# A change to a kernel

A Trainium2 kernel in raw Bass. Each change is traced through the code before it is run; then its result is given, and at the end why.

## The inputs

From the reference program:

~~~python
kernel_name = 'mk_cond_resid_d4_seqx_r2_8cd747'
~~~

The reference program's inputs, by name, type and shape:

~~~text
x: float32 [8, 512, 512]
cond_1024: float32 [8, 512]
mask_Bx1x1xS_ff0: float32 [8, 1, 1, 512]
L0_cond_w_W: float32 [1024, 1024]
L0_cond_w_b: float32 [1024]
L0_cond_wx_W: float32 [512, 512]
L0_cond_wx_b: float32 [512]
L0_cond_wh_W: float32 [512, 512]
L0_cond_wh_b: float32 [512]
L1_cond_Wx: float32 [512, 512]
L1_cond_Wh: float32 [512, 512]
L1_cond_b: float32 [512]
L2_cond_Wx: float32 [512, 512]
L2_cond_Wh: float32 [512, 512]
L2_cond_b: float32 [512]
L3_cond_c_attn_w: float32 [512, 1536]
L3_cond_c_attn_b: float32 [1536]
L3_cond_c_proj_w: float32 [512, 512]
L3_cond_c_proj_b: float32 [512]
L3_cond_uk_w: float32 [512, 512]
L3_cond_uk_b: float32 [512]
L3_cond_uv_w: float32 [512, 512]
L3_cond_uv_b: float32 [512]
~~~

## The kernel

This version passes the check below. Parts that the changes do not touch are left out, as marked.

~~~python
from contextlib import ExitStack
import concourse.bass as bass
from concourse import mybir
F32 = mybir.dt.float32
ALU = mybir.AluOpType
ACT = mybir.ActivationFunctionType
AX = mybir.AxisListType
P = 128
B, T, D = 8, 512, 512
KC = D // P
CH = 16
NCH = T // CH
N = CH * B
# ... lines 14 to 19 left out
BIAS_AT = {}
# ... lines 21 to 34 left out
def plan(m):
# ... lines 36 to 38 left out
    chunk_ops = [[] for _ in range(CH)]
    if m < NCH - 1:
        chunk_ops[0].append(("stage", 0, m + 1))
    at = 1
    for layer, c in ((1, m - 1), (2, m - 3)):
        if 0 <= c < NCH:
            chunk_ops[at].append(("add", layer - 1, c))
            chunk_ops[at + 1].append(("stage", layer, c))
        at += 2
    if 0 <= m - 5 < NCH:
        chunk_ops[at].append(("add", 2, m - 5))
# ... lines 50 to 66 left out
def scan_block(nc, mem, sems, plans, steps, S, first, i):
    s = sems
    X, stage, h0, h12, xw0, xw12 = mem.X, mem.stage, mem.h0, mem.h12, mem.xw0, mem.xw12
    def counts(per_step):
        out = [0]
        for u, t in steps:
            out.append(out[-1] + per_step(u, t))
# ... lines 74 to 80 left out
    for u, t in steps:
        for kind, layer, c in plans[u]["chunk_ops"][t]:
            q += 1
            if kind == "stage":
# ... lines 85 to 94 left out
    with nc.Block(no_gpsimd_drain=True) as block:
        @block.tensor
        def _(pe):
            def main0(n, u, t):
# ... lines 99 to 101 left out
                for k in range(KC):
                    for j in range(KC):
                        mm = pe.matmul(mem.ps0[32 * j:32 * j + B, 0:G0 // KC * P],
                                       h0[:, us, k, ts, :], mem.wh0[:, k, j, :],
                                       start=(k == 0), stop=(k == KC - 1))
                mm.then_inc(s.main0_done, 1)
            def main12(n, u, t, ks):
# ... lines 109 to 111 left out
                for k in ks:
                    for l in plans[u]["scan12"]:
                        for j in range(2):
                            at = 32 * (2 * l + j)
                            mm = pe.matmul(mem.ps12[at:at + B, 0:2 * P],
# ... lines 117 to 119 left out
                if ks[-1] == KC - 1:
                    mm.then_inc(s.main12_done, 1)
            fill = 0
            for n, (u, t) in enumerate(steps):
# ... lines 124 to 128 left out
                if p["scan0"]:
                    pe.wait_ge(s.rows0_copied, n0[n] + 1)
                    for g in range(G0 // KC):
                        mm = pe.transpose(mem.tp0[:, g * P:(g + 1) * P],
                                          mem.rows0[:, g * P:(g + 1) * P], mem.ident[:, :])
                    mm.then_inc(s.turned0, 1)
                if p["scan12"]:
                    main12(n, u, t, (2, 3))
                for layer, g in p["fills"][t]:
# ... lines 138 to 141 left out
                    for k in range(KC):
                        mm = pe.matmul(mem.fillps[fill % 2][:, 0:N], w[:, k, g * P:(g + 1) * P],
                                       stage[layer][:, k, :], start=(k == 0), stop=(k == KC - 1))
                    mm.then_inc(s.fill_done, 1)
                    fill += 1
                if p["scan12"]:
                    pe.wait_ge(s.rows12_copied, n12[n] + 1)
                    for g in range(2):
                        mm = pe.transpose(mem.tp12[:, g * P:(g + 1) * P],
                                          mem.rows12[:, g * P:(g + 1) * P], mem.ident[:, :])
                    mm.then_inc(s.turned12, 1)
        @block.scalar
        def _(act):
# ... lines 155 to 161 left out
            for n, (u, t) in enumerate(steps):
# ... lines 163 to 169 left out
                if p["scan0"]:
                    act.wait_ge(s.main0_done, n0[n] + 1)
                    nc.scalar.copy(mem.rows0[:, :], mem.ps0[:, 0:G0 // KC * P]).then_inc(s.rows0_copied, 1)
# ... lines 173 to 178 left out
                if p["scan12"]:
                    act.wait_ge(s.main12_done, n12[n] + 1)
                    nc.scalar.copy(mem.rows12[:, :], mem.ps12[:, 0:2 * P]).then_inc(s.rows12_copied, 1)
# ... lines 182 to 185 left out
        def _(dve):
            kept = [0]
            def pre12(n, u, t):
# ... lines 189 to 191 left out
                nc.vector.tensor_tensor(
# ... lines 193 to 195 left out
                    ALU.add).then_inc(s.pre12, 1)
            def keep_fills(u, t):
                for layer, g in plans[u]["fills"][t]:
                    kept[0] += 1
                    dve.wait_ge(s.fill_done, kept[0])
                    if layer == 0:
                        at = g if g < 2 * KC else g + KC
                        dst = xw0[:, 1 - u, at, :, :]
                        bias = BIAS_AT["w_b"] + g if g < 2 * KC else BIAS_AT["wx_b"] + g - 2 * KC
                    else:
                        dst = xw12[:, 1 - u, layer - 1, g, :, :]
                        bias = BIAS_AT[f"b{layer}"] + g
                    nc.vector.tensor_scalar(
                        dst, mem.fillps[(kept[0] - 1) % 2][:, 0:N].rearrange("p (t b) -> p t b", b=B),
                        mem.biasT[:, bias:bias + 1], None, ALU.add).then_inc(s.fill_kept, 1)
            for n, (u, t) in enumerate(steps):
# ... lines 212 to 219 left out
                if p["scan0"]:
                    dve.wait_ge(s.turned0, n0[n] + 1)
                    nc.vector.tensor_tensor(
                        mem.pre0[:, :, :],
                        mem.tp0[:, 0:G0 // KC * P].rearrange("p (g c) -> p g c", c=32)[:, :, 0:B],
                        xw0[:, u, 0:G0, t, :], ALU.add).then_inc(s.pre0, 1)
                    dve.wait_ge(s.gates0, n0[n] + 1)
                    nc.vector.tensor_tensor(mem.gated0[:, :, :], mem.gates0[:, 0:KC, :],
                                            mem.pre0[:, 2 * KC:G0, :], ALU.mult).then_inc(s.gated0, 1)
                    dve.wait_ge(s.gated0, n0[n] + 1)
                    nc.vector.tensor_tensor(mem.mem0[:, :, :], mem.gated0[:, :, :],
                                            xw0[:, u, G0:XW, t, :], ALU.add).then_inc(s.memory0, 1)
                    dve.wait_ge(s.tanh0, n0[n] + 1)
                    dve.wait_ge(s.blend0, 2 * n0[n] + 2)
                    nc.vector.tensor_tensor(mem.fresh0[:, :, :], mem.keep0[:, :, :],
                                            mem.tanh0[:, :, :], ALU.mult).then_inc(s.fresh0, 1)
                    dve.wait_ge(s.fresh0, n0[n] + 1)
                    nc.vector.tensor_tensor(h0[:, u, :, t, :], mem.fresh0[:, :, :],
                                            mem.held0[:, :, :], ALU.add).then_inc(s.h0_new, 1)
# ... lines 239 to 243 left out
        def _(pool):
            def x_chunk(c):
                if i is None:
                    return X[:, :, :, c * CH:(c + 1) * CH]
                return X[:, :, :, bass.ds(i * (2 * CH) + c * CH, CH)]
            done = 0
            for n, (u, t) in enumerate(steps):
                p = plans[u]
                for kind, layer, c in p["chunk_ops"][t]:
                    if kind == "stage":
# ... lines 254 to 260 left out
                    else:
# ... lines 262 to 267 left out
                        nc.gpsimd.tensor_tensor(x_chunk(c), x_chunk(c),
                                                ring.rearrange("p k t b -> p k b t"),
                                                ALU.add).then_inc(s.chunk_op, 1)
                    done += 1
                if p["scan0"]:
# ... lines 273 to 276 left out
                    nc.gpsimd.tensor_scalar(mem.keep0[:, :, :], mem.gates0[:, KC:2 * KC, :],
                                            -1.0, 1.0, ALU.mult, ALU.add).then_inc(s.blend0, 1)
                    nc.gpsimd.tensor_tensor(mem.held0[:, :, :], mem.gates0[:, KC:2 * KC, :],
                                            h0[:, us, :, ts, :], ALU.mult).then_inc(s.blend0, 1)
def add_last_chunk(nc, mem):
    with nc.Block(no_gpsimd_drain=True) as block:
        @block.gpsimd
        def _(pool):
            last = mem.X[:, :, :, T - CH:T]
            nc.gpsimd.tensor_tensor(last, last,
                                    mem.h12[:, (NCH - 1) % 2, 1, :, :, :].rearrange("p k t b -> p k b t"), ALU.add)
def setup(nc, mem, sems, a):
    s = sems
    NT = T // P
    tiles = [(b, tc) for b in range(B) for tc in range(NT)]
    loads = []
    for k in range(KC):
        rows = slice(k * P, (k + 1) * P)
        hrows = slice(D + k * P, D + (k + 1) * P)
        for g, src in enumerate((a["w_W"][hrows, 0:D], a["w_W"][hrows, D:2 * D], a["wh_W"][rows, :])):
            loads.append((mem.wh0[:, k, :, g * P:(g + 1) * P], src.rearrange("p (j c) -> p j c", c=P)))
        loads.append((mem.wx[0][:, k, 0:2 * D], a["w_W"][rows, :]))
        loads.append((mem.wx[0][:, k, 2 * D:3 * D], a["wx_W"][rows, :]))
    for l in (1, 2):
        loads.append((mem.wx[l][:, :, :], a[f"L{l}_Wx"].rearrange("(k p) n -> p k n", p=P)))
        loads.append((mem.wh12[:, l - 1, :, :], a[f"L{l}_Wh"].rearrange("(k p) n -> p k n", p=P)))
# ... lines 303 to 305 left out
    with nc.Block(no_gpsimd_drain=True) as block:
        @block.sync
        def _(sp):
            sp.dma_start(mem.cond_rows[0:B, :], a["cond"]).then_inc(s.small_in, 16)
            for name, n in BIAS_ROWS:
                at = BIAS_AT[name]
                sp.dma_start(mem.bias_rows[at:at + n, :],
                             a[names[name]].rearrange("(r c) -> r c", c=P)).then_inc(s.small_in, 16)
            for q, (b, tc) in enumerate(tiles):
# ... lines 315 to 319 left out
        def _(act):
            for dst, src in loads:
                act.dma_start(dst, src).then_inc(s.weights_in, 16)
            for q, (b, tc) in enumerate(tiles):
                if q % 2:
                    act.wait_ge(s.x_turned, q + 1)
                    nc.scalar.copy(mem.X[:, :, b, tc * P:(tc + 1) * P],
# ... lines 327 to 329 left out
        def _(pool):
            nc.gpsimd.memset(mem.ident[:, :], 0.0).then_inc(s.ident, 1)
            pool.wait_ge(s.ident, 1)
            nc.gpsimd.affine_select(out=mem.ident[:, :], in_=mem.ident[:, :], compare_op=ALU.not_equal,
                                    fill=1.0, base=0, pattern=[[-1, P]],
                                    channel_multiplier=1).then_inc(s.ident, 1)
# ... lines 336 to 338 left out
            nc.gpsimd.tensor_copy(mem.stage[0][:, :, :].rearrange("p k (t b) -> p k b t", b=B),
                                  mem.X[:, :, :, 0:CH]).then_inc(s.chunk_op, 1)
        @block.tensor
        def _(pe):
            pe.wait_ge(s.ident, 2)
            pe.wait_ge(s.small_in, 16 * (1 + len(BIAS_ROWS)))
            for k in range(KC):
                pe.transpose(mem.fillps[0][:, B * k:B * (k + 1)],
                             mem.cond_rows[0:B, k * P:(k + 1) * P], mem.ident[0:B, 0:B])
            pe.transpose(mem.fillps[1][:, 0:NBIAS], mem.bias_rows[0:NBIAS, :],
                         mem.ident[0:NBIAS, 0:NBIAS]).then_inc(s.small_turned, 1)
            for q in range(len(tiles)):
# ... lines 351 to 353 left out
                for k in range(KC):
                    mm = pe.transpose(mem.xps[q % 2][:, k * P:(k + 1) * P],
                                      mem.xrows[:, q % XR, k * P:(k + 1) * P], mem.ident[:, :])
                mm.then_inc(s.x_turned, 1)
# ... lines 358 to 360 left out
            for f, (layer, g) in enumerate(fills_of(-1)):
                if f >= 2:
                    pe.wait_ge(s.fill_kept, f - 1)
                for k in range(KC):
                    mm = pe.matmul(mem.fillps[f % 2][:, 0:N], mem.wx[0][:, k, g * P:(g + 1) * P],
                                   mem.stage[0][:, k, :], start=(k == 0), stop=(k == KC - 1))
                mm.then_inc(s.fill_done, 1)
        @block.vector
        def _(dve):
# ... lines 370 to 380 left out
            for slot in range(SLOTS):
                for g in range(KC):
                    at = BIAS_AT["wh_b"] + g
                    addend = mem.xw0[:, slot, G0 - KC + g, :, :]
                    nc.vector.tensor_scalar(addend, addend, mem.biasT[:, at:at + 1], None, ALU.add)
            for q, (b, tc) in enumerate(tiles):
                if q % 2 == 0:
                    dve.wait_ge(s.x_turned, q + 1)
                    nc.vector.tensor_copy(mem.X[:, :, b, tc * P:(tc + 1) * P],
                                          mem.xps[q % 2][:, :].rearrange("p (k t) -> p k t", k=KC)).then_inc(s.x_kept0, 1)
            for f, (layer, g) in enumerate(fills_of(-1)):
                dve.wait_ge(s.fill_done, f + 1)
                at = g if g < 2 * KC else g + KC
                bias = BIAS_AT["w_b"] + g if g < 2 * KC else BIAS_AT["wx_b"] + g - 2 * KC
                nc.vector.tensor_scalar(mem.xw0[:, 0, at, :, :],
                                        mem.fillps[f % 2][:, 0:N].rearrange("p (t b) -> p t b", b=B),
                                        mem.biasT[:, bias:bias + 1], None, ALU.add).then_inc(s.fill_kept, 1)
HG = 4
HPG = 4
HD = P // HPG
QC = T // P
# ... lines 402 to 408 stand in the diff
TRI = [0, P, 3 * P, 6 * P, 10 * P]
def attention_setup(nc, mem, sems, a):
    s = sems
    uk_rows, uv_rows = mem.probsT[:, 0, :, :], mem.probsT[:, 1, :, :]
    ukT, uvT = mem.probsT[:, 2, :, :], mem.probsT[:, 3, :, :]
    turns = [(rows, dst, o, k) for rows, dst in ((uk_rows, ukT), (uv_rows, uvT)) for k in range(KC) for o in range(KC)]
    NTURN = len(turns) // KC
    with nc.Block(no_gpsimd_drain=True) as block:
        @block.sync
        def _(sp):
# ... lines 419 to 424 left out
            sp.dma_start(mem.w_qkv[:, :, :], a["qkv_w"].rearrange("(k p) n -> p k n", p=P)).then_inc(s.weights_in, 16)
            sp.dma_start(mem.w_proj[:, :, :], a["proj_w"].rearrange("(k p) n -> p k n", p=P)).then_inc(s.weights_in, 16)
            sp.wait_ge(s.weights_in, 32)
        @block.gpsimd
        def _(pool):
            nc.gpsimd.memset(mem.ones[:, :], 1.0).then_inc(s.ident, 1)
            nc.gpsimd.memset(mem.drop_masked[:, :], 0.0).then_inc(s.zeroed, 1)
            nc.gpsimd.memset(mem.drop_kept[:, :], LOWEST).then_inc(s.zeroed, 1)
            pool.wait_ge(s.zeroed, 2)
            nc.gpsimd.affine_select(out=mem.drop_masked[:, :], in_=mem.drop_masked[:, :],
                                    compare_op=ALU.is_ge, fill=FAR_DOWN, base=0,
                                    pattern=[[-1, P]], channel_multiplier=1).then_inc(s.zeroed, 1)
# ... lines 437 to 442 stand in the diff
        def _(pe):
            pe.wait_ge(s.ident, 1)
            pe.wait_ge(s.small_in, 32)
            for q in range(2):
# ... lines 447 to 452 stand in the diff
                    pe.wait_ge(s.turn_kept, q - 1)
                for r in range(KC):
                    rows, dst, o, k = turns[q * KC + r]
                    mm = pe.transpose(mem.banks[2 + q % 2][:, o * P:(o + 1) * P],
                                      rows[:, o, k * P:(k + 1) * P], mem.ident[:, :])
                mm.then_inc(s.turned, 1)
            pe.wait_ge(s.turn_kept, NTURN)
            for q, wT in enumerate((ukT, uvT)):
                for o in range(KC):
                    for k in range(KC):
                        mm = pe.matmul(mem.banks[4 + q][:, B * o:B * (o + 1)],
                                       wT[:, k, o * P:(o + 1) * P], mem.condT[:, k, :],
                                       start=(k == 0), stop=(k == KC - 1))
            mm.then_inc(s.image_made, 1)
        @block.vector
# ... lines 468 to 475 stand in the diff
            for q in range(NTURN):
                dve.wait_ge(s.turned, q + 1)
                _, dst, _, k = turns[q * KC]
                nc.vector.tensor_copy(dst[:, k, :], mem.banks[2 + q % 2][:, :]).then_inc(s.turn_kept, 1)
            dve.wait_ge(s.image_made, 1)
            dve.wait_ge(s.image_zero, 2)
            for q, (dst, name) in enumerate(((mem.k_image, "uk_b"), (mem.v_image, "uv_b"))):
                for hg in range(HG):
                    for g in range(HPG):
                        rows = slice(HD * g, HD * (g + 1))
                        col = BIAS_AT[name] + hg
                        nc.vector.tensor_scalar(dst[rows, :, hg, g], mem.banks[4 + q][rows, B * hg:B * (hg + 1)],
                                                mem.biasT[rows, col:col + 1], None, ALU.add)
            at = BIAS_AT["qkv_b"]
            nc.vector.tensor_scalar(mem.q_bias[:, :], mem.biasT[:, at:at + HG], HD ** -0.5, None, ALU.mult)
def attention_batch(nc, mem, sems, a, out, b):
    s = sems
    units = [(hg, qc) for hg in range(HG) for qc in range(QC)]
    at_start = [("k", 0), ("q", 0), ("image", 0)]
# ... lines 495 to 504 stand in the diff
    def group_ended(i):
        v = i - LAG
        return units[v][0] if 0 <= v < UNITS and units[v][1] == QC - 1 else None
    with nc.Block(no_gpsimd_drain=True) as block:
        @block.sync
        def _(sp):
            sp.dma_start(mem.mask_row[0:1, :], a["mask"][bass.ds(b, 1), :]).then_inc(s.small_in, 16)
            for tc in range(QC):
                sp.wait_ge(s.out_rows, tc + 1)
                sp.dma_start(out[bass.ds(b, 1), tc * P:(tc + 1) * P, :].rearrange("o t n -> (o t) n"),
                             mem.out_rows[:, tc % 2, :]).then_inc(s.out_sent[tc % 2], 16)
            sp.wait_ge(s.out_sent[0], 16 * QC // 2)
            sp.wait_ge(s.out_sent[1], 16 * QC // 2)
        @block.tensor
        def _(pe):
            def product(kind, c):
                bank = mem.banks[6]
                n = place[kind, c]
                if n:
                    pe.wait_ge(s.product_kept, n)
                if kind == "image":
                    for qc in range(QC):
# ... lines 527 to 532 stand in the diff
                                       mem.w_qkv[:, k, 2 * D:3 * D], start=(k == 0), stop=(k == KC - 1))
# ... lines 534 to 540 stand in the diff
                hg, qc = units[i]
                n = P * (qc + 1)
                pe.wait_ge(s.queries_alone, i + 1)
                for g in range(HPG):
                    if i:
                        pe.wait_ge(s.scores_read, HPG * (i - 1) + g + 1)
# ... lines 547 to 590 stand in the diff
                if i < UNITS:
                    for job in ahead[i]:
                        product(*job)
                    scores(i)
                if group_ended(i - 1) is not None:
                    weigh(group_ended(i - 1))
                if i < UNITS:
                    for job in at_step[i]:
                        product(*job)
                if LAG <= i < UNITS + LAG:
                    turn(i - LAG)
            pe.wait_ge(s.weighed_kept, HG)
            for tc in range(QC):
                for k in range(KC):
                    pe.matmul(mem.banks[tc][:, :], mem.attnT[:, k, tc * P:(tc + 1) * P],
                              mem.w_proj[:, k, :], start=(k == 0), stop=False, skip_group_check=True)
                for k in range(KC):
                    mm = pe.matmul(mem.banks[tc][:, k * P:(k + 1) * P], mem.xT[:, k, tc * P:(tc + 1) * P],
                                   mem.ident[:, :], start=False, stop=(k == KC - 1), skip_group_check=True)
                mm.then_inc(s.projected, 1)
# ... lines 611 to 637 stand in the diff
                if i >= LAG:
                    keep_turn(i - LAG)
        @block.vector
        def _(dve):
            def keep(kind, c):
                dve.wait_ge(s.product_done, place[kind, c] + 1)
                bank = mem.banks[6]
                if kind == "k":
                    col = BIAS_AT["qkv_b"] + HG + c
                    ins = nc.vector.tensor_scalar(mem.kT[:, c % 2, :], bank[:, :], mem.biasT[:, col:col + 1],
                                                  None, ALU.add)
                elif kind == "q":
                    if c:
                        dve.wait_ge(s.queries_alone, QC * c)
                    ins = nc.vector.tensor_scalar(mem.qT[:, :], bank[:, :], HD ** -0.5,
# ... lines 653 to 658 stand in the diff
            def scores_of(i):
                hg, qc = units[i]
# ... lines 661 to 680 stand in the diff
                dve.wait_ge(s.top, i + 1)
                nc.vector.tensor_scalar(mem.neg_max[:, slot, :], mem.top[:, :], -1.0, None,
                                        ALU.mult).then_inc(s.maxima_ready, 1)
# ... lines 684 to 702 stand in the diff
                    nc.vector.tensor_copy(mem.addends[:, at:at + n], mem.mask_all[:, 0:n])
                nc.vector.tensor_tensor(mem.addends[:, at + n:at + n + P], mem.mask_all[:, n:n + P],
                                        mem.drop_masked[:, :], ALU.add)
# ... lines 706 to 716 stand in the diff
                        keep(*job)
                    scores_of(i)
                if 1 <= i <= UNITS:
                    normalise(i - 1)
                if i < UNITS:
                    for job in at_step[i]:
                        keep(*job)
                hg = group_ended(i - 1) if i else None
                if hg is not None:
                    dve.wait_ge(s.weighed, hg + 1)
                    nc.vector.tensor_copy(mem.attnT[:, hg, :], mem.banks[7][:, :]).then_inc(s.weighed_kept, 1)
            for tc in range(QC):
                dve.wait_ge(s.projected, tc + 1)
                if tc >= 2:
                    dve.wait_ge(s.out_sent[tc % 2], 16)
                nc.vector.tensor_tensor(mem.out_rows[:, tc % 2, :], mem.banks[tc][:, :],
                                        mem.bias_tiles[:, 1, :], ALU.add).then_inc(s.out_rows, 1)
# ... lines 734 to 740 stand in the diff
                if i >= 2:
                    pool.wait_ge(s.scores_done, HPG * (i - 1))
                nc.gpsimd.tensor_tensor(mem.q_alone[:, i % 2, :, :],
# ... lines 744 to 762 stand in the diff
        def new(name):
            self.all.append(sem(name))
            return self.all[-1]
        self.small_in = new("small_in")
        self.weights_in = new("weights_in")
        self.small_turned = new("small_turned")
        self.small_kept = new("small_kept")
        self.bias_kept = new("bias_kept")
        self.zeroed = new("zeroed")
        self.ident = new("ident")
# ... lines 773 to 795 left out
        self.rows_made = new("rows_made")
        self.turned = new("turned")
        self.turn_kept = new("turn_kept")
        self.image_made = new("image_made")
        self.image_zero = new("image_zero")
        self.image_b = new("image_b")
        self.image_kept = new("image_kept")
        self.queries_alone = new("queries_alone")
        self.head_zero = new("head_zero")
        self.x_in_place = new("x_in_place")
        self.mask_made = new("mask_made")
        self.addends_ready = new("addends_ready")
        self.product_done = new("product_done")
        self.product_kept = new("product_kept")
# ... lines 810 to 817 stand in the diff
        self.weighed = new("weighed")
        self.weighed_kept = new("weighed_kept")
        self.projected = new("projected")
        self.out_rows = new("out_rows")
        self.x_in = [new(f"x_in{q}") for q in range(4)]
        self.out_sent = [new(f"out_sent{q}") for q in range(2)]
def build(nc, a, out):
    mem = Mem()
    with ExitStack() as ctx:
        def sb(stack, name, shape):
            return stack.enter_context(nc.sbuf_tensor(name, shape, F32))
        def bank(name):
            return ctx.enter_context(nc.psum_tensor(name, [P, 512], F32))
        sems = Signals(lambda name: ctx.enter_context(nc.semaphore(name)))
        nums = [x.num for x in sems.all]
        assert nums == list(range(nums[0], nums[0] + len(nums)))
        mem.sem_range = range(nums[0], nums[-1] + 1)
        banks = [bank(f"bank{q}") for q in range(8)]
        mem.ps0, mem.ps12, mem.tp0, mem.tp12 = banks[0:4]
        mem.fillps = banks[4:6]
        mem.xps = banks[6:8]
        mem.X = sb(ctx, "X", [P, KC, B, T])
        mem.ident = sb(ctx, "ident", [P, P])
        mem.biasT = sb(ctx, "biasT", [P, NBIAS])
        mem.condT = sb(ctx, "condT", [P, KC, B])
        mem.banks = banks
# ... lines 844 to 876 left out
        mem.w_qkv = sb(ctx, "w_qkv", [P, KC, 3 * D])
        mem.w_proj = sb(ctx, "w_proj", [P, KC, D])
        mem.bias_tiles = sb(ctx, "bias_tiles", [P, 2, D])
        mem.drop_masked = sb(ctx, "drop_masked", [P, P])
        mem.drop_kept = sb(ctx, "drop_kept", [P, P])
        mem.ones = sb(ctx, "ones", [P, P])
        mem.k_image = sb(ctx, "k_image", [P, B, HG, HPG])
        mem.v_image = sb(ctx, "v_image", [P, B, HG, HPG])
        mem.head_rows = sb(ctx, "head_rows", [P, HPG])
        mem.q_bias = sb(ctx, "q_bias", [P, HG])
# ... lines 887 to 892 stand in the diff
        mem.qT = sb(ctx, "qT", [P, T])
# ... lines 894 to 911 stand in the diff
        mem.sums = sb(ctx, "sums", [P, RING, HPG])
        mem.scales = sb(ctx, "scales_sb", [P, RING, HPG])
        mem.out_rows = mem.probs[:, 0:1, 0:2, 0:T].rearrange("p r g t -> p (r g) t")
        with nc.Fori(0, B) as b:
            attention_batch(nc, mem, sems, a, out, b)
            clear_signals(nc, mem)
_INPUTS = {"x": "x", "cond": "cond_1024", "mask": "mask_Bx1x1xS_ff0",
           "w_W": "L0_cond_w_W", "w_b": "L0_cond_w_b", "wx_W": "L0_cond_wx_W", "wx_b": "L0_cond_wx_b",
           "wh_W": "L0_cond_wh_W", "wh_b": "L0_cond_wh_b", "L1_Wx": "L1_cond_Wx", "L1_Wh": "L1_cond_Wh",
           "L1_b": "L1_cond_b", "L2_Wx": "L2_cond_Wx", "L2_Wh": "L2_cond_Wh", "L2_b": "L2_cond_b",
# ... lines 922 to 924 left out
def kernel(**inputs):
# ... lines 926 to 931 left out
    for short, name in _INPUTS.items():
        v = _np.ascontiguousarray(inputs[name])
        arrays[f"in_{name}_dram"] = v
        args[short] = nc.dram_tensor(f"in_{name}_dram", v.shape, _mybir.dt.from_np(v.dtype), kind="ExternalInput").ap()
    args["mask"] = args["mask"].rearrange("b o1 o2 t -> (b o1 o2) t")
    out = nc.dram_tensor("out_0_dram", (8, 512, 512), _mybir.dt.float32, kind="ExternalOutput").ap()
# ... lines 938 to 940 left out
~~~

## The check

Each version is built for the chip and then run in the instruction-level simulator with its race detector on. The run must end, and the outputs must be finite and agree with the reference within bounds. A version can fail by a data race, a semaphore race, a deadlock, NaN or inf, wrong values, a read of memory that it has not written, or a refusal by the build. The simulator fills memory that was never written with NaN and refuses most reads of bytes that still belong to an earlier tile.

## Change 1, to the kernel above

~~~diff
--- before.py
+++ after.py
@@ -402,7 +402,10 @@
 UNITS = HG * QC
 RING = 3
 LAG = 2
-TURNS = HPG + 1
+PER_TURN = [4, 2, 1, 1]
+TURNS = [HPG // n + 1 for n in PER_TURN]
+EXTRAS = 2
+FAR = 32
 MASK_OUT = -10000.0
 FAR_DOWN = -1.0e30
 LOWEST = -3.0e38
@@ -437,6 +440,8 @@
             nc.gpsimd.affine_select(out=mem.drop_kept[:, :], in_=mem.drop_kept[:, :],
                                     compare_op=ALU.is_ge, fill=0.0, base=0,
                                     pattern=[[-1, P]], channel_multiplier=1).then_inc(s.zeroed, 1)
+            nc.gpsimd.memset(mem.probs_extra[:, :], 0.0)
+            nc.gpsimd.memset(mem.head_wide[:, :], 0.0).then_inc(s.head_wide, 1)
             nc.gpsimd.memset(mem.k_image[:, :, :, :], 0.0).then_inc(s.image_zero, 1)
             nc.gpsimd.memset(mem.v_image[:, :, :, :], 0.0).then_inc(s.image_zero, 1)
         @block.tensor
@@ -447,6 +452,8 @@
                 mm = pe.matmul(mem.banks[q][:, :], mem.ones[0:1, :], mem.row_biases[0:1, q, :],
                                start=True, stop=True)
             mm.then_inc(s.rows_made, 1)
+            pe.wait_ge(s.head_wide, 2)
+            pe.transpose(mem.banks[6][:, 0:P], mem.head_wide[:, :], mem.ident[:, :]).then_inc(s.head_turned, 1)
             pe.wait_ge(s.image_in, 32)
             for q in range(NTURN):
                 if q >= 2:
@@ -468,8 +475,14 @@
         def _(dve):
             nc.vector.memset(mem.head_rows[:, :], 0.0).then_inc(s.head_zero, 1)
             dve.wait_ge(s.head_zero, 1)
+            dve.wait_ge(s.head_wide, 1)
             for g in range(HPG):
                 nc.vector.memset(mem.head_rows[HD * g:HD * (g + 1), g:g + 1], 1.0)
+                ins = nc.vector.memset(mem.head_wide[HD * g:HD * (g + 1), :].rearrange("p (q c) -> p q c", q=QC)[:, :, EXTRAS * g], 1.0)
+            ins.then_inc(s.head_wide, 1)
+            nc.vector.memset(mem.tail_sum[:, :], 0.0)
+            dve.wait_ge(s.head_turned, 1)
+            nc.vector.tensor_copy(mem.head_block[:, :], mem.banks[6][:, 0:P])
             dve.wait_ge(s.rows_made, 1)
             for q in range(2):
                 nc.vector.tensor_copy(mem.bias_tiles[:, q, :], mem.banks[q][:, :])
@@ -495,10 +508,14 @@
     at_step = {i: [] for i in range(UNITS)}
     for qc in range(QC):
         at_step[qc].append(("v", qc))
+    at_step[QC].append(("hidden", 0))
     for hg in range(1, HG):
         at_step[QC * hg - 3].append(("k", hg))
         at_step[QC * hg - 1].append(("q", hg))
     ahead = {i: [("image", units[i][0])] if i and units[i][1] == 0 else [] for i in range(UNITS)}
+    turned_by = [0]
+    for _, qc in units:
+        turned_by.append(turned_by[-1] + TURNS[qc])
     place = {}
     for job in at_start + [job for i in range(UNITS) for job in ahead[i] + at_step[i]]:
         place[job] = len(place)
@@ -527,6 +544,10 @@
                         mm = pe.matmul(bank[:, HPG * qc:HPG * (qc + 1)],
                                        mem.qT[:, qc * P:(qc + 1) * P], mem.k_image_b[:, c, :],
                                        start=True, stop=True)
+                elif kind == "hidden":
+                    for kc in range(1, QC):
+                        mm = pe.matmul(bank[:, :], mem.hidden_w[:, kc - 1, :], mem.v[:, kc, :],
+                                       start=(kc == 1), stop=(kc == QC - 1))
                 elif kind == "v":
                     for k in range(KC):
                         mm = pe.matmul(bank[:, :], mem.xT[:, k, c * P:(c + 1) * P],
@@ -534,7 +555,8 @@
                 else:
                     at = (0 if kind == "q" else D) + c * P
                     for k in range(KC):
-                        mm = pe.matmul(bank[:, :], mem.w_qkv[:, k, at:at + P], mem.xT[:, k, :],
+                        mm = pe.matmul(bank[:, :], mem.w_qkv[:, k, at:at + P],
+                                       mem.X[:, k, bass.ds(b, 1), :].rearrange("p o t -> p (o t)"),
                                        start=(k == 0), stop=(k == KC - 1))
                 mm.then_inc(s.product_done, 1)
             def scores(i):
@@ -547,44 +569,54 @@
                     pe.matmul(mem.banks[g][:, 0:n], mem.q_alone[:, i % 2, g, :],
                               mem.kT[:, hg % 2, 0:n], start=True, stop=True).then_inc(s.scores_done, 1)
             def turn(v):
-                for g in range(TURNS):
-                    q = TURNS * v + g
+                qc = units[v][1]
+                n, per = qc + 1, PER_TURN[qc]
+                for r in range(TURNS[qc]):
+                    q = turned_by[v] + r
                     if q >= 2:
                         pe.wait_ge(s.turn_kept, q - 1)
                     bank = mem.banks[4 + q % 2]
-                    if g < HPG:
-                        pe.wait_ge(s.probs_ready, HPG * v + g + 1)
-                        for kc in range(QC):
-                            mm = pe.transpose(bank[:, kc * P:(kc + 1) * P],
-                                              mem.probs[:, v % RING, g, kc * P:(kc + 1) * P], mem.ident[:, :])
+                    if r < HPG // per:
+                        for h in range(per):
+                            g = per * r + h
+                            pe.wait_ge(s.probs_ready, HPG * v + g + 1)
+                            for kc in range(n):
+                                at = EXTRAS + kc * P
+                                mm = pe.transpose(bank[:, (h * n + kc) * P:(h * n + kc + 1) * P],
+                                                  mem.probs[:, v % RING, g, at:at + P], mem.ident[:, :])
                     else:
-                        mm = pe.transpose(bank[0:HPG, 0:P], mem.probs[:, v % RING, :, T], mem.ident[:, :])
+                        mm = pe.matmul(bank[FAR * qc:FAR * qc + EXTRAS * HPG, 0:P],
+                                       mem.extras[:, v % RING, :], mem.ident[:, :], start=True, stop=True)
                     mm.then_inc(s.turned, 1)
             def weigh(hg):
-                pe.wait_ge(s.turn_kept, TURNS * QC * (hg + 1))
+                pe.wait_ge(s.turn_kept, turned_by[QC * (hg + 1)])
                 if hg == 0:
-                    pe.wait_ge(s.product_kept, place["v", QC - 1] + 1)
+                    pe.wait_ge(s.product_kept, place["hidden", 0] + 1)
                 else:
                     pe.wait_ge(s.weighed_kept, hg)
-                pe.matmul(mem.banks[7][:, :], mem.v_image_T[0:HPG, hg, :], mem.probs_image[0:HPG, :],
+                pe.matmul(mem.banks[7][:, :], mem.v_extra[:, hg, :], mem.probs_extra[:, :],
                           start=True, stop=False, skip_group_check=True)
                 for kc in range(QC):
                     for g in range(HPG):
                         at = HD * (HPG * hg + g)
-                        mm = pe.matmul(mem.banks[7][HD * g:HD * (g + 1), :], mem.v[:, kc, at:at + HD],
-                                       mem.probsT[:, g, kc, :], start=False, stop=(kc == QC - 1),
+                        mm = pe.matmul(mem.banks[7][HD * g:HD * (g + 1), kc * P:T], mem.v[:, kc, at:at + HD],
+                                       mem.probsT[:, g, kc, kc * P:T], start=False, stop=(kc == QC - 1),
                                        skip_group_check=True)
                 mm.then_inc(s.weighed, 1)
             pe.wait_ge(s.small_in, 16)
             pe.matmul(mem.banks[7][:, :], mem.ones[0:1, :], mem.mask_row[0:1, :],
-                      start=True, stop=True).then_inc(s.rows_made, 1)
+                      start=True, stop=True)
+            for kc in range(QC):
+                mm = pe.matmul(mem.banks[4][:, kc:kc + 1], mem.mask_row[0:1, kc * P:(kc + 1) * P],
+                               mem.ones[0:1, 0:1], start=True, stop=True)
+            mm.then_inc(s.rows_made, 1)
             pe.wait_ge(s.image_b, 2)
             for hg in range(HG):
-                mm = pe.transpose(mem.banks[5][0:HPG, hg * P:(hg + 1) * P], mem.v_image_b[:, hg, :], mem.ident[:, :])
+                mm = pe.transpose(mem.banks[5][:, hg * P:(hg + 1) * P], mem.v_image_wide[:, hg, :], mem.ident[:, :])
             mm.then_inc(s.image_made, 1)
-            pe.wait_ge(s.x_in_place, 1)
             for job in at_start:
                 product(*job)
+            pe.wait_ge(s.x_in_place, 1)
             pe.wait_ge(s.addends_ready, 1)
             pe.wait_ge(s.image_kept, 1)
             for i in range(UNITS + LAG + 1):
@@ -611,27 +643,36 @@
         @block.scalar
         def _(act):
             def exps(i):
-                if REFILLS[i]:
-                    act.wait_ge(s.refilled, REFILLS[i])
+                n = P * (units[i][1] + 1)
                 act.wait_ge(s.maxima_ready, i + 1)
+                nc.scalar.activation(mem.probs[:, i % RING, :, 0], mem.neg_max[:, i % RING, :], ACT.Exp,
+                                     bias=mem.masked_max[:, 0:1])
                 for g in range(HPG):
-                    row = mem.probs[:, i % RING, g, :]
+                    row = mem.probs[:, i % RING, g, 1:EXTRAS + n]
                     nc.scalar.activation(row, row, ACT.Exp, bias=mem.neg_max[:, i % RING, g:g + 1],
                                          accum_out=mem.sums[:, i % RING, g:g + 1]).then_inc(s.exps_done, 1)
             def keep_turn(v):
                 hg, qc = units[v]
                 if qc == 0 and hg:
                     act.wait_ge(s.weighed, hg)
-                for g in range(TURNS):
-                    q = TURNS * v + g
+                n, per = qc + 1, PER_TURN[qc]
+                for r in range(TURNS[qc]):
+                    q = turned_by[v] + r
                     act.wait_ge(s.turned, q + 1)
                     bank = mem.banks[4 + q % 2]
-                    if g < HPG:
-                        nc.scalar.copy(mem.probsT[:, g, :, qc * P:(qc + 1) * P],
-                                       bank[:, :].rearrange("p (k q) -> p k q", k=QC)).then_inc(s.turn_kept, 1)
+                    if r < HPG // per:
+                        nc.scalar.copy(mem.probsT[:, per * r:per * (r + 1), 0:n, qc * P:(qc + 1) * P],
+                                       bank[:, 0:per * n * P].rearrange("p (h k q) -> p h k q", h=per, k=n)).then_inc(s.turn_kept, 1)
                     else:
-                        nc.scalar.copy(mem.probs_image[0:HPG, qc * P:(qc + 1) * P],
-                                       bank[0:HPG, 0:P]).then_inc(s.turn_kept, 1)
+                        rows = slice(FAR * qc, FAR * qc + EXTRAS * HPG)
+                        nc.scalar.copy(mem.probs_extra[rows, qc * P:(qc + 1) * P],
+                                       bank[rows, 0:P]).then_inc(s.turn_kept, 1)
+            act.wait_ge(s.masked_ready, 1)
+            for qc in range(QC - 1):
+                nc.scalar.activation(mem.hidden_rows[:, qc, (qc + 1) * P:T], mem.masked_all[:, (qc + 1) * P:T], ACT.Exp,
+                                     bias=mem.neg_masked[:, 0:1], accum_out=mem.tail_sum[:, qc:qc + 1])
+            nc.scalar.activation(mem.hidden_col[:, :], mem.masked_col[:, :], ACT.Exp,
+                                 bias=mem.neg_masked[:, 0:1]).then_inc(s.hidden_exp, 1)
             for i in range(UNITS + LAG):
                 if 1 <= i <= UNITS:
                     exps(i - 1)
@@ -653,6 +694,14 @@
                                                   mem.q_bias[:, c:c + 1], ALU.mult, ALU.add)
                 elif kind == "v":
                     ins = nc.vector.tensor_tensor(mem.v[:, c, :], bank[:, :], mem.bias_tiles[:, 0, :], ALU.add)
+                elif kind == "hidden":
+                    nc.vector.tensor_tensor(mem.hidden_v[:, :].rearrange("p (h c) -> p h c", h=HG),
+                                            bank[:, :].rearrange("p (h c) -> p h c", h=HG),
+                                            mem.head_block[:, :].unsqueeze(1).to_broadcast([P, HG, P]),
+                                            ALU.mult).then_inc(s.hidden_v, 1)
+                    dve.wait_ge(s.hidden_v, 1)
+                    ins = nc.vector.tensor_tensor(mem.v_extra[:, :, :], mem.v_extra[:, :, :],
+                                                  mem.hidden_v[:, :].rearrange("p (h c) -> p h c", h=HG), ALU.add)
                 else:
                     ins = nc.vector.tensor_copy(mem.image_scores[:, c % 2, :], bank[:, 0:HPG * QC])
                 ins.then_inc(s.product_kept, 1)
@@ -661,20 +710,20 @@
                 n = P * (qc + 1)
                 slot = i % RING
                 if i >= RING:
-                    dve.wait_ge(s.turned, TURNS * (i - RING + 1))
+                    dve.wait_ge(s.turned, turned_by[i - RING + 1])
                 for g in range(HPG):
                     dve.wait_ge(s.scores_done, HPG * i + g + 1)
                     nc.vector.tensor_tensor_reduce(
-                        out=mem.probs[:, slot, g, 0:n], in0=mem.banks[g][:, 0:n],
+                        out=mem.probs[:, slot, g, EXTRAS:EXTRAS + n], in0=mem.banks[g][:, 0:n],
                         in1=mem.addends[:, TRI[qc]:TRI[qc] + n], scale=1.0, scalar=LOWEST,
                         op0=ALU.add, op1=ALU.max,
                         accum_out=mem.maxima[:, slot, g:g + 1]).then_inc(s.scores_read, 1)
                 dve.wait_ge(s.scores_read, HPG * (i + 1))
-                diag = mem.probs[:, slot, :, qc * P:n]
+                diag = mem.probs[:, slot, :, EXTRAS + qc * P:EXTRAS + n]
                 nc.vector.tensor_tensor(diag, diag, mem.replacing[:, qc, :].unsqueeze(1).to_broadcast([P, HPG, P]), ALU.max)
                 dve.wait_ge(s.product_kept, place["image", hg] + 1)
                 image = mem.image_scores[:, hg % 2, HPG * qc:HPG * (qc + 1)]
-                nc.vector.tensor_copy(mem.probs[:, slot, :, T], image)
+                nc.vector.tensor_copy(mem.probs[:, slot, :, 1], image)
                 nc.vector.scalar_tensor_tensor(out=mem.top[:, :], in0=mem.maxima[:, slot, :],
                                                scalar=mem.masked_max[:, 0:1], in1=image,
                                                op0=ALU.max, op1=ALU.max).then_inc(s.top, 1)
@@ -684,19 +733,32 @@
             def normalise(i):
                 slot = i % RING
                 dve.wait_ge(s.exps_done, HPG * (i + 1))
+                qc = units[i][1]
+                nc.vector.scalar_tensor_tensor(out=mem.sums[:, slot, :], in0=mem.probs[:, slot, :, 0],
+                                               scalar=mem.tail_sum[:, qc:qc + 1], in1=mem.sums[:, slot, :],
+                                               op0=ALU.mult, op1=ALU.add).then_inc(s.scales, 1)
+                dve.wait_ge(s.scales, 2 * i + 1)
                 nc.vector.reciprocal(mem.scales[:, slot, :], mem.sums[:, slot, :]).then_inc(s.scales, 1)
-                dve.wait_ge(s.scales, i + 1)
+                dve.wait_ge(s.scales, 2 * i + 2)
+                nc.vector.tensor_tensor(mem.extras[:, slot, :].rearrange("p (g e) -> p g e", e=EXTRAS),
+                                        mem.probs[:, slot, :, 0:EXTRAS],
+                                        mem.scales[:, slot, :].unsqueeze(2).to_broadcast([P, HPG, EXTRAS]), ALU.mult)
                 for g in range(HPG):
-                    row = mem.probs[:, slot, g, :]
+                    row = mem.probs[:, slot, g, EXTRAS:EXTRAS + P * (qc + 1)]
                     nc.vector.tensor_scalar(row, row, mem.scales[:, slot, g:g + 1], None,
                                             ALU.mult).then_inc(s.probs_ready, 1)
-            nc.vector.tensor_copy(mem.xT[:, :, :], mem.X[:, :, bass.ds(b, 1), :].rearrange("p k o t -> p k (o t)")).then_inc(s.x_in_place, 1)
             dve.wait_ge(s.rows_made, 1)
             nc.vector.tensor_copy(mem.mask_all[:, :], mem.banks[7][:, :]).then_inc(s.mask_made, 1)
             nc.vector.tensor_scalar(mem.masked_all[:, :], mem.banks[7][:, :], MASK_OUT, None,
                                     ALU.add).then_inc(s.mask_made, 1)
+            nc.vector.tensor_scalar(mem.masked_col[:, :], mem.banks[4][:, 0:QC], MASK_OUT, None, ALU.add)
             dve.wait_ge(s.mask_made, 2)
-            nc.vector.tensor_reduce(mem.masked_max[:, :], mem.masked_all[:, :], AX.X, ALU.max)
+            nc.vector.tensor_reduce(mem.masked_max[:, :], mem.masked_all[:, :], AX.X, ALU.max).then_inc(s.mask_made, 1)
+            for job in at_start[:2]:
+                keep(*job)
+            dve.wait_ge(s.mask_made, 3)
+            nc.vector.tensor_scalar(mem.neg_masked[:, :], mem.masked_max[:, :], -1.0, None,
+                                    ALU.mult).then_inc(s.masked_ready, 1)
             for qc in range(QC):
                 at, n = TRI[qc], P * qc
                 if qc:
@@ -706,11 +768,17 @@
                 ins = nc.vector.tensor_tensor(mem.replacing[:, qc, :], mem.masked_all[:, n:n + P],
                                               mem.drop_kept[:, :], ALU.add)
             ins.then_inc(s.addends_ready, 1)
+            keep(*at_start[2])
             dve.wait_ge(s.image_made, 1)
-            nc.vector.tensor_copy(mem.v_image_T[0:HPG, :, :], mem.banks[5][0:HPG, :].rearrange("p (h c) -> p h c", h=HG)).then_inc(s.image_kept, 1)
+            nc.vector.tensor_copy(mem.v_extra[:, :, :], mem.banks[5][:, :].rearrange("p (h c) -> p h c", h=HG)).then_inc(s.image_kept, 1)
+            nc.vector.tensor_copy(mem.xT[:, :, :], mem.X[:, :, bass.ds(b, 1), :].rearrange("p k o t -> p k (o t)")).then_inc(s.x_in_place, 1)
             dve.wait_ge(s.addends_ready, 1)
-            for job in at_start:
-                keep(*job)
+            dve.wait_ge(s.hidden_exp, 1)
+            dve.wait_ge(s.image_b, 2)
+            for kc in range(1, QC):
+                dst = mem.hidden_w[:, kc - 1, :].rearrange("p (q g e) -> p q g e", q=QC, e=EXTRAS)[:, 0:kc, 0:HPG, 0]
+                nc.vector.tensor_copy(dst, mem.hidden_col[:, kc:kc + 1].unsqueeze(2).to_broadcast([P, kc, HPG]))
+            dve.wait_ge(s.image_kept, 1)
             for i in range(UNITS + LAG + 2):
                 if i < UNITS:
                     for job in ahead[i]:
@@ -734,7 +802,11 @@
         @block.gpsimd
         def _(pool):
             nc.gpsimd.tensor_copy(mem.k_image_b[:, :, :], mem.k_image[:, bass.ds(b, 1), :, :].rearrange("p o h g -> p (o h) g")).then_inc(s.image_b, 1)
-            nc.gpsimd.tensor_copy(mem.v_image_b[:, :, :], mem.v_image[:, bass.ds(b, 1), :, :].rearrange("p o h g -> p (o h) g")).then_inc(s.image_b, 1)
+            nc.gpsimd.memset(mem.widened[:, :, :], 0.0).then_inc(s.wide_zero, 1)
+            pool.wait_ge(s.wide_zero, 1)
+            nc.gpsimd.tensor_copy(
+                mem.v_image_wide[:, :, :].rearrange("p h (q g e) -> p h q g e", q=QC, e=EXTRAS)[:, :, :, 0:HPG, 1],
+                mem.v_image[:, bass.ds(b, 1), :, :].rearrange("p o h g -> p (o h) g").unsqueeze(2).to_broadcast([P, HG, QC, HPG])).then_inc(s.image_b, 1)
             def queries_alone(i):
                 hg, qc = units[i]
                 pool.wait_ge(s.product_kept, place["q", hg] + 1)
@@ -744,19 +816,8 @@
                                         mem.qT[:, qc * P:(qc + 1) * P].unsqueeze(1).to_broadcast([P, HPG, P]),
                                         mem.head_rows[:, :].unsqueeze(2).to_broadcast([P, HPG, P]),
                                         ALU.mult).then_inc(s.queries_alone, 1)
-            queries_alone(0)
-            pool.wait_ge(s.mask_made, 2)
-            for i, (hg, qc) in enumerate(units):
-                if i + 1 < UNITS:
-                    queries_alone(i + 1)
-                n = P * (qc + 1)
-                if n == T:
-                    continue
-                if i >= RING:
-                    pool.wait_ge(s.turned, TURNS * (i - RING + 1))
-                nc.gpsimd.tensor_copy(mem.probs[:, i % RING, :, n:T],
-                                      mem.masked_all[:, n:T].unsqueeze(1).to_broadcast([P, HPG, T - n])).then_inc(s.refilled, 1)
-REFILLS = [hg * (QC - 1) + min(qc + 1, QC - 1) for hg in range(HG) for qc in range(QC)]
+            for i in range(UNITS):
+                queries_alone(i)
 class Signals:
     def __init__(self, sem):
         self.all = []
@@ -810,8 +871,13 @@
         self.scores_done = new("scores_done")
         self.scores_read = new("scores_read")
         self.top = new("top")
+        self.head_wide = new("head_wide")
+        self.head_turned = new("head_turned")
+        self.hidden_v = new("hidden_v")
+        self.masked_ready = new("masked_ready")
+        self.hidden_exp = new("hidden_exp")
+        self.wide_zero = new("wide_zero")
         self.maxima_ready = new("maxima_ready")
-        self.refilled = new("refilled")
         self.exps_done = new("exps_done")
         self.scales = new("scales")
         self.probs_ready = new("probs_ready")
@@ -887,6 +953,10 @@
         mem.probsT = sb(ctx, "probsT", [P, HPG, QC, T])
         mem.xT = sb(ctx, "xT", [P, KC, T])
         mem.row_biases = mem.xT[:, 0:2, :]
+        mem.probs_extra = sb(ctx, "probs_extra", [P, T])
+        mem.head_block = sb(ctx, "head_block", [P, P])
+        mem.tail_sum = sb(ctx, "tail_sum", [P, QC])
+        mem.head_wide = mem.xT[:, 2, 0:P]
         mem.q_alone = sb(ctx, "q_alone", [P, 2, HPG, P])
         attention_setup(nc, mem, sems, a)
         clear_signals(nc, mem)
@@ -894,18 +964,25 @@
         mem.kT = sb(ctx, "kT", [P, 2, T])
         mem.v = sb(ctx, "v", [P, QC, D])
         mem.attnT = sb(ctx, "attnT", [P, HG, T])
-        mem.probs = sb(ctx, "probs", [P, RING, HPG, T + 1])
-        mem.probs_image = sb(ctx, "probs_image", [P, T])
-        mem.mask_row = mem.probs_image
+        mem.probs = sb(ctx, "probs", [P, RING, HPG, EXTRAS + T])
+        mem.extras = sb(ctx, "extras", [P, RING, HPG * EXTRAS])
+        mem.mask_row = mem.qT
         mem.mask_all = mem.v[:, 0, :]
-        mem.masked_all = sb(ctx, "masked_all", [P, T])
+        mem.widened = mem.attnT[:, 0:2, :]
+        mem.v_image_wide = mem.attnT[:, 0, :].rearrange("p (h c) -> p h c", h=HG)
+        mem.hidden_w = mem.attnT[:, 1, 0:(QC - 1) * P].rearrange("p (k c) -> p k c", k=QC - 1)
+        mem.hidden_rows = mem.probs[:, RING - 1, :, :]
+        mem.masked_all = mem.attnT[:, 3, :]
+        mem.hidden_v = mem.attnT[:, 3, :]
+        mem.masked_col = sb(ctx, "masked_col", [P, QC])
+        mem.hidden_col = sb(ctx, "hidden_col", [P, QC])
+        mem.neg_masked = sb(ctx, "neg_masked", [P, 1])
         mem.masked_max = sb(ctx, "masked_max", [P, 1])
         mem.addends = sb(ctx, "addends", [P, TRI[-1]])
         mem.replacing = sb(ctx, "replacing", [P, QC, P])
         mem.image_scores = sb(ctx, "image_scores", [P, 2, HPG * QC])
         mem.k_image_b = sb(ctx, "k_image_b", [P, HG, HPG])
-        mem.v_image_b = sb(ctx, "v_image_b", [P, HG, HPG])
-        mem.v_image_T = sb(ctx, "v_image_T", [P, HG, P])
+        mem.v_extra = sb(ctx, "v_extra", [P, HG, P])
         mem.maxima = sb(ctx, "maxima", [P, RING, HPG])
         mem.top = sb(ctx, "top_sb", [P, HPG])
         mem.neg_max = sb(ctx, "neg_max", [P, RING, HPG])
~~~

### Trace

1. The hunks, in order:
   - Constants: `TURNS` becomes [2, 3, 5, 5]; `EXTRAS=2`, `FAR=32`.
   - Setup: `probs_extra`, `head_wide` (in `xT[:,2]`), `head_block` through bank 6, `tail_sum`; semaphores `head_wide`, `head_turned`.
   - Schedule: a `hidden` job at step 4, and `turned_by`.
   - PE: the hidden product in bank 6, X read directly, packed turns in banks 4/5, triangular `weigh`, mask columns in bank 4, image transposes in bank 5.
   - ACT: column 0 of probs, shorter rows, hidden exponentials.
   - DVE: hidden keep, `extras`, sums plus tail, reordered start.
   - Pool: widened image; the refills are removed.
   - Semaphores: six added, `refilled` removed. Buffers: several become views of `attnT`, `qT` and probs.

2. Setup. Can DVE set ones in `head_wide` before Pool's zeros land? `dve.wait_ge(s.head_wide, 1)` precedes the memsets. Only the last DVE memset increments, giving 2, and PE waits for 2. DVE's increment follows its wait on Pool's, so the count has one meaning. `row_biases` holds `xT[:,0:2]`, so index 2 is disjoint. PE signals `rows_made` before waiting for `head_wide`; DVE needs `head_turned` first and `rows_made` later, so no cycle forms. Pool's `probs_extra` memset has no increment of its own, but Pool's later `image_zero` increments are awaited by DVE and the consumers are in a later block.

3. Layout. P = 4·16·2, so the row of (q,g,e) is 32q+2g+e. `head_wide[32g.., 32q+2g]=1`, transposed, makes `head_block[32q+2g, p]=1` for p of head g. The extras matmul writes rows `32*qc` to `32*qc+7` in (g e) order, which agrees. The image stands at e=1 and the hidden sum at e=0. For qc=3 the output starts at partition 96, a legal column position by the Trainium skill's page "TensorE: Matmul & The Clock Gate".

4. Start of a batch. `mask_row` is now `qT`. Could keep("q",0) overwrite it early? DVE waits for product_done 2, which PE reaches after its mask matmuls; the skill states that matmuls start and complete in order. Bank 4 gets four one-column matmuls, each with start; a start clears bits and leaves data, so columns 0 to 2 survive. DVE reads bank 4 after `rows_made`. The next write of bank 4 is turn(0), behind `probs_ready` from a much later DVE instruction.

5. Is the reordered start a cycle? PE: rows_made, image_b 2, image_made, k0, q0 (waits kept 1), image0 (waits kept 2), x_in_place. DVE: masks, keep k0 and q0, masked_ready, addends, keep image0, `v_extra`, `xT`, then hidden_exp. ACT needs only masked_ready. Pool's image_b needs only wide_zero. Each wait has its producer earlier. The k and q products read X through `bass.ds(b, 1)`; nothing in this phase writes X, and `v` products come after x_in_place.

6. The views of attnT. Row 0 is `v_image_wide`: Pool zeros it, waits `wide_zero`, then fills; PE transposes it after image_b 2. Its first overwrite is weighed group 0. Row 1 is `hidden_w`: DVE waits image_b 2, hence after Pool's zeroing; PE reads it in the hidden product; the overwrite is group 1. Row 3 is `masked_all`, then `hidden_v`: ACT's reads end by hidden_exp, which DVE awaits before the loop, and DVE's own reads precede. No live range overlaps. `hidden_rows` is probs slot 2; DVE writes that slot at scores_of(2), after hidden_exp.

7. Hidden job. Jobs at step 3 include v3 and q1; step 4 has image1 ahead, then hidden. PE waits product_kept equal to its place, so v1 to v3 are stored. DVE writes `hidden_v`, waits its semaphore, then updates `v_extra`, whose first write was awaited by image_kept 1. `weigh(0)` waits kept for hidden, at PE trip 6; hidden is kept at DVE trip 4. For DVE trip 4, scores_of(4) waits turned_by[2]=5, met by turn(1) on PE trip 3. That advances.

8. Turns. Unit 0: q=0 carries 4 heads of one block (512 columns, bank 4), q=1 the extras (bank 5). Unit 1: q=2..4, two heads of two blocks. Unit 3: q=10..14, one head of four blocks. Each trip has one `turned` and one `turn_kept`; the wait q−1 frees the bank used at q−2. ACT copies the same (h k q) order. Sum per group is 15, so weigh(3) waits 60, the total. At i=6 weigh(0) precedes turn(4), and ACT's keep_turn(4) waits weighed 1 after its keep_turn(3): no cycle.

9. Is `extras` ready when the last turn reads it? It has no increment, but four later DVE instructions carry probs_ready and PE waits the fourth; the skill gives DVE as a strict FIFO. Reuse: scores_of(i) waits turned_by[i−2], covering turn(i−3) entirely, before normalise(i). The same wait covers probs. The removed refill left columns above n unwritten; exps stops at `EXTRAS + n`, and turns read only kc<n.

10. Normalise. ACT accumulates columns 1..n+1 into sums; DVE adds column 0 times tail. `scales` reaches 2i+1, then 2i+2, each awaited before its read, which the skill's VectorE page requires for a same-engine statistic. `tail_sum[:,3]` is zero from setup. Column 0 is exp(masked_max − max), and hidden weights are exp(masked − masked_max), so their product is the original probability.

11. `weigh`. The first matmul covers the whole bank with start, setting all bits; block kc then adds only to columns kc·128 to 511. `probsT[:,g,kc]` is written for query blocks qc≥kc, exactly the range read. Rows of `probs_extra` outside their block stay zero. Columns 0..383 get no stop flag in the last trip, but `skip_group_check=True` is set, and the skill says the last flag has no effect on hardware.

12. Legality. Pool operands are all in SBUF. DVE's hidden multiply has one PSUM input. The widened Pool copy has three free dims. Buffers shrink: probs_image, masked_all and v_image_T (6 KiB) go, probs_extra, v_extra and head_block (4.5 KiB) come, the rest being small.

13. No fault follows from the printed lines. The riskiest new access is `masked_all`/`hidden_v` sharing attnT row 3 with ACT's reads; `dve.wait_ge(s.hidden_exp, 1)` closes it. Residual doubt lies in PE's register-addressed X operand and the unseen lines. A pass is the forecast.

Verdict before the run: it passes the check (chance of passing: 83 in 100).

### Result

The version passed the check.

## Why change 1 passed

A near version was refused by the build:

~~~text
AssertionError: matmul: the stationary operand (lhsT) lowers to [[6168, 128], [514, 4], [1, 2]], which must be a [K, M] pattern with exactly one free dimension (got 3 dims including the partition dim); slice or rearrange lhsT so its free dims merge (the compiler back end: "RHS AP can only have one free dimension")
  line 989, in build: attention_batch(nc, mem, sems, a, out, b)
  line 535, in attention_batch: @block.tensor
  line 633, in _: turn(i - LAG)
  line 588, in turn: mm = pe.transpose(bank[FAR * qc:FAR * qc + EXTRAS * HPG, 0:P],
~~~

From that version to this one (the hunks that bear on the fault; 2 others are left out):

~~~diff
--- before.py
+++ after.py
@@ -586,6 +586,6 @@
                                                   mem.probs[:, v % RING, g, at:at + P], mem.ident[:, :])
                     else:
-                        mm = pe.transpose(bank[FAR * qc:FAR * qc + EXTRAS * HPG, 0:P],
-                                          mem.probs[:, v % RING, :, 0:EXTRAS], mem.ident[:, :])
+                        mm = pe.matmul(bank[FAR * qc:FAR * qc + EXTRAS * HPG, 0:P],
+                                       mem.extras[:, v % RING, :], mem.ident[:, :], start=True, stop=True)
                     mm.then_inc(s.turned, 1)
             def weigh(hg):
@@ -741,6 +741,9 @@
                 nc.vector.reciprocal(mem.scales[:, slot, :], mem.sums[:, slot, :]).then_inc(s.scales, 1)
                 dve.wait_ge(s.scales, 2 * i + 2)
+                nc.vector.tensor_tensor(mem.extras[:, slot, :].rearrange("p (g e) -> p g e", e=EXTRAS),
+                                        mem.probs[:, slot, :, 0:EXTRAS],
+                                        mem.scales[:, slot, :].unsqueeze(2).to_broadcast([P, HPG, EXTRAS]), ALU.mult)
                 for g in range(HPG):
-                    row = mem.probs[:, slot, g, 0:EXTRAS + P * (qc + 1)]
+                    row = mem.probs[:, slot, g, EXTRAS:EXTRAS + P * (qc + 1)]
                     nc.vector.tensor_scalar(row, row, mem.scales[:, slot, g:g + 1], None,
                                             ALU.mult).then_inc(s.probs_ready, 1)
@@ -963,4 +966,5 @@
         mem.attnT = sb(ctx, "attnT", [P, HG, T])
         mem.probs = sb(ctx, "probs", [P, RING, HPG, EXTRAS + T])
+        mem.extras = sb(ctx, "extras", [P, RING, HPG * EXTRAS])
         mem.mask_row = mem.qT
         mem.mask_all = mem.v[:, 0, :]
~~~

The easiest place to break is the extras turn on PE. In the near version `mem.probs[:, v % RING, :, 0:EXTRAS]` was the stationary operand. Its message gives `[[6168, 128], [514, 4], [1, 2]]`: four heads lie 514 elements apart (`EXTRAS + T`), two columns each, so the two free dims cannot merge, and the builder allows "exactly one free dimension". The rule comes from the message.

Here DVE first multiplies those columns by `mem.scales` into `mem.extras`, allocated as `[P, RING, HPG * EXTRAS]`. Then `mem.extras[:, v % RING, :]` is eight adjacent elements per partition, one free dim. The matmul against `mem.ident` gives the same (g e) rows that `head_block`, `hidden_w` and `v_image_wide` assume.

The new buffer needs its own ordering. The write stands before four `probs_ready` increments on DVE, and `pe.wait_ge(s.probs_ready, HPG * v + g + 1)` reaches the fourth before the extras turn. Reuse of a slot is held by `dve.wait_ge(s.turned, turned_by[i - RING + 1])`. The stationary operands over `head_wide`, `v_image_wide`, `hidden_w` and `mask_row` also have one free dim each.

The near run stopped while building, so none of its lines was simulated, those of the two hunks left out included.

The trace in hindsight. The forecast was right. Step 9 decided it for the new buffer, closing the order and reuse of `extras` by `probs_ready` and `turned_by`; steps 5 to 8 closed the views and the waits. Step 12 leaves a gap: it checks memories, the PSUM input count and the Pool dims, but never counts the free dims of PE's stationary operands, which is where the near version broke. The result settles, for the build and the simulator, step 13's doubt over the register-addressed X operand and the lines left out; a chip run is not shown.

To carry over. When a change feeds a strided slice of a larger tile to a matmul or transpose as the stationary operand, write out its pattern and check that the free dims merge into one. If a packed copy is made instead, check its write and its reuse against the semaphores.
